# A change to a kernel

A Trainium2 kernel in raw Bass. Each change is traced through the code before it is run; then its result is given, and at the end why.

## The inputs

From the reference program:

~~~python
kernel_name = 'mk_xattn_ffn_d2_seqx_r4_88db03'
~~~

The reference program's inputs, by name, type and shape:

~~~text
x: float32 [8, 512, 256]
ctx_1024: float32 [8, 512, 256]
mask_BxS2_bf1: bool [8, 512]
L0_xattn_Wq: float32 [256, 256]
L0_xattn_bq: float32 [256]
L0_xattn_Wk: float32 [256, 256]
L0_xattn_bk: float32 [256]
L0_xattn_Wv: float32 [256, 256]
L0_xattn_bv: float32 [256]
L0_xattn_Wo: float32 [256, 256]
L0_xattn_bo: float32 [256]
L0_ffn_gate_w: float32 [16, 256]
L0_ffn_e_bias: float32 [16]
L0_ffn_gate_proj: float32 [16, 128, 256]
L0_ffn_up_proj: float32 [16, 128, 256]
L0_ffn_down_proj: float32 [16, 256, 128]
L0_ffn_shared_gate_w: float32 [128, 256]
L0_ffn_shared_up_w: float32 [128, 256]
L0_ffn_shared_down_w: float32 [256, 128]
L1_xattn_gm: float32 [256]
L1_xattn_bm: float32 [256]
L1_xattn_gl: float32 [256]
L1_xattn_bl: float32 [256]
L1_xattn_Wq: float32 [256, 1024]
L1_xattn_Wk: float32 [256, 1024]
L1_xattn_Wv: float32 [256, 1024]
L1_xattn_Wo: float32 [1024, 256]
L1_ffn_gate_w: float32 [8, 256]
L1_ffn_w_gate: float32 [8, 256, 352]
L1_ffn_w_up: float32 [8, 256, 352]
L1_ffn_w_down: float32 [8, 352, 256]
L1_ffn_sw_gate: float32 [256, 704]
L1_ffn_sw_up: float32 [256, 704]
L1_ffn_sw_down: float32 [704, 256]
~~~

## The kernel

This version passes the check below. Parts that the changes do not touch are left out, as marked.

~~~python
from contextlib import ExitStack
import concourse.bass as bass
from concourse import mybir
P = 128
B, S, D = 8, 512, 256
TPB = S // P
NT = B * TPB
DC = D // P
EPS = 1e-5
H0 = 16
HD0 = D // H0
STRIDE = 16
KPH = S // STRIDE
SCALE0 = HD0 ** -0.5
E0, G0, I0 = 16, 4, 128
PG0 = E0 // G0
TOPG0, TOPK0 = 2, 4
N0 = E0 + 1
H1, HD1 = 16, 64
INNER = H1 * HD1
KEYS = 2 * S
NKT = KEYS // P
SCALE1 = HD1 ** -0.5
NPAIR = H1 // 2
NQUAD = H1 // 4
MASKED = 1.0e30
# ... lines 27 to 30 left out
ROUTE_SCALE = 2.5
# ... lines 32 to 34 left out
ALU = mybir.AluOpType
ACT = mybir.ActivationFunctionType
AX = mybir.AxisListType
HI, LO = 0, 1
PASSES = [(LO, HI), (HI, LO), (HI, HI)]
class Counted:
    def __init__(self, sem, base=0):
        self.sem, self.base, self.n = sem, base, 0
    def done(self, instruction, by=1):
        instruction.then_inc(self.sem, by)
        self.n += by
        return self.base + self.n
    def now(self):
        return self.base + self.n
def scope(nc, ctx):
    def sb(name, shape, dt=F32):
        return ctx.enter_context(nc.sbuf_tensor(name, shape, dt))
    def ps(name, shape, dt=F32):
        return ctx.enter_context(nc.psum_tensor(name, shape, dt))
    def sem(name):
        return ctx.enter_context(nc.semaphore(name))
    return sb, ps, sem
def ln_sems(sem, tag):
    return {n: sem(f"{tag}_{n}") for n in ("stats", "cleared", "moments", "var", "sd", "rstd", "xhat")}
LN_STATS, LN_ONE = TPB, 1
# ... lines 60 to 75 left out
def ln_scalar(act, s, n, ve):
    act.wait_ge(s["var"], n + 1)
    act.activation(ve[:, :], ve[:, :], ACT.Sqrt).then_inc(s["sd"], 1)
def layer0_attention(nc, io, res, ident):
    with ExitStack() as ctx:
        sb, ps, sem = scope(nc, ctx)
        xT = sb("a_xT", [P, DC, B * S])
        cT = sb("a_cT", [P, DC, B * S])
        with ExitStack() as inner:
# ... lines 85 to 98 left out
            with nc.Block() as block:
                @block.sync
                def _(sp):
                    with sp.Fori(0, B // 2) as i:
                        for k in range(2):
                            b = 2 * i + k
                            sp.wait_ge(x_out, b + 1)
                            sp.dma_start(res[:, bass.ds(b * TPB, TPB), :],
                                         io["x"][bass.ds(b, 1)].rearrange("b (t p) d -> p (b t) d", p=P)
                                         ).then_inc(x_in[k], 16)
                @block.gpsimd
                def _(pool):
                    with pool.Fori(0, B // 2) as i:
                        for k in range(2):
                            b = 2 * i + k
                            pool.wait_ge(c_out, b + 1)
                            for t in range(TPB):
                                hpt = P // KPH
                                pool.dma_start(cin[:, k, t, :],
                                               io["ctx"][bass.ds(b, 1)].rearrange(
                                                   "b (j h) d -> (b h) j d", h=STRIDE)[t * hpt:(t + 1) * hpt]
                                               ).then_inc(c_in[k], 16)
                @block.vector
                def _(dve):
                    for k in range(2):
                        dve.memset(ahead[:, k:k + 1], 0.0).then_inc(x_out, 1)
                    with dve.Fori(0, B // 2) as i:
                        for k in range(2):
                            b = 2 * i + k
                            dve.wait_ge(x_in[k], 16 * i + 16)
                            ln_vector(dve, ls, b, lambda t: res[:, bass.ds(b * TPB + t, 1), :].rearrange(
                                "p a d -> p (a d)"), st, mv, ve, rs, lambda t: xh[:, k, t, :])
                            dve.wait_ge(x_turned, b + 1)
                            dve.tensor_copy(xT[:, :, bass.ds(b * S, S)], px[k][:, :, :]).then_inc(x_out, 1)
                @block.scalar
                def _(act):
                    for k in range(2):
                        act.copy(ahead[:, 2 + k:3 + k], ident[:, 0:1]).then_inc(c_out, 1)
                    with act.Fori(0, B // 2) as i:
                        for k in range(2):
                            b = 2 * i + k
                            ln_scalar(act, ls, b, ve)
                            act.wait_ge(c_turned, b + 1)
                            act.copy(cT[:, :, bass.ds(b * S, S)], pc[k][:, :, :]).then_inc(c_out, 1)
                @block.tensor
                def _(pe):
# ... lines 145 to 161 left out
        with ExitStack() as inner:
# ... lines 163 to 167 left out
            KT = sb2("a_KT", [P, DC, S // 2])
            VT = sb2("a_VT", [P, DC, S // 2])
            QT = sb2("a_QT", [P, DC, S])
# ... lines 171 to 173 left out
            PT = sb2("a_PT", [P, 4, S])
            OT = sb2("a_OT", [P, DC, S])
# ... lines 176 to 190 left out
            with nc.Block() as block:
                @block.sync
                def _(sp):
                    for n in "qkvo":
                        sp.dma_start(w[n][:, :, :], io[f"w{n}0"]).then_inc(w_in, 16)
                    for n in "qkv":
                        sp.dma_start(bias[n][:, :], io[f"b{n}0"]).then_inc(w_in, 16)
                    sp.dma_start(bo[:, :], io["bo0"].partition_broadcast(P)).then_inc(w_in, 16)
                @block.gpsimd
                def _(pool):
                    for k, (free, n) in enumerate(((v_ready, 2), (o_ready, 2), (y_added, 2), (p_ready, 1),
                                                   (shifted, 1), (s_done, 1), (vk_turned, 1), (pv_done, 1))):
                        pool.memset(ahead[:, k:k + 1], 0.0).then_inc(free, n)
                    pool.memset(own[:, :], 1.0).then_inc(own_ready, 1)
                    pool.wait_ge(own_ready, 1)
                    v = own[:, :].rearrange("p (h j) -> p h j", j=KPH)
                    pool.affine_select(out=v, in_=v, compare_op=ALU.is_ge, fill=0.0, base=0,
                                       pattern=[[-HD0, H0 // 2], [0, KPH]], channel_multiplier=1).then_inc(own_ready, 1)
                    pool.wait_ge(own_ready, 2)
                    pool.affine_select(out=v, in_=v, compare_op=ALU.is_ge, fill=0.0, base=HD0 - 1,
                                       pattern=[[HD0, H0 // 2], [0, KPH]], channel_multiplier=-1).then_inc(own_ready, 1)
                @block.tensor
                def _(pe):
                    pe.wait_ge(w_in, 128)
                    with pe.Fori(0, B) as b:
                        pe.wait_ge(v_ready, b * 2 + 2)
# ... lines 217 to 236 left out
                        def scores(qt):
                            if qt == 0:
                                pe.wait_ge(k_ready, b * 2 + 2)
                                pe.wait_ge(q_ready, b * 2 + 2)
                                pe.wait_ge(y_added, b * 2 + 2)
                            else:
                                pe.wait_ge(shifted, b * TPB + qt)
                            for c in range(DC):
                                last = pe.matmul(pS[:, qt % 2, c * 256:(c + 1) * 256],
                                                 QT[:, c, qt * P:(qt + 1) * P], KT[:, c, :], start=True, stop=True)
                            last.then_inc(s_done, 1)
# ... lines 248 to 277 left out
                def _(dve):
                    dve.wait_ge(w_in, 128)
                    dve.wait_ge(own_ready, 3)
                    with dve.Fori(0, B) as b:
# ... lines 282 to 298 left out
                            def heads(a):
                                return a.rearrange("p (h j) -> p h j", j=KPH)
                            def each(a):
                                return a.rearrange("p (h o) -> p h o", o=1).to_broadcast([P, H0, KPH])
# ... lines 303 to 333 left out
                def _(act):
                    with act.Fori(0, B) as b:
                        act.wait_ge(vk_turned, b + 2)
                        act.wait_ge(pv_done, 2 * b + 1)
                        act.copy(Vk[:, :, :].rearrange("p a d -> p (a d)"), pT[:, 0, :]).then_inc(vk_ready, 1)
                        for qt in range(TPB):
                            n = b * TPB + qt + 1
# ... lines 341 to 346 left out
def moe_routes(nc, io, res, ident, XH, Wt, tag, E, route):
    with ExitStack() as ctx:
        sb, ps, sem = scope(nc, ctx)
# ... lines 350 to 352 left out
        st = sb(f"{tag}_st", [P, TPB, 6])
# ... lines 354 to 363 left out
        with nc.Block() as block:
            @block.sync
            def _(sp):
                sp.dma_start(gate[:, :, :], io[f"{tag}_gate"]).then_inc(gate_in, 16)
                r["sync"](sp)
            @block.vector
            def _(dve):
                with dve.Fori(0, B // 2) as i:
                    for k in range(2):
                        b = 2 * i + k
                        ln_vector(dve, ls, b, lambda t: res[:, bass.ds(b * TPB + t, 1), :].rearrange(
                            "p a d -> p (a d)"), st, mv, ve, rs, lambda t: xh[:, k, t, :])
                        dve.wait_ge(x_copied, b + 3)
                        dve.tensor_copy(XH[:, HI, :, bass.ds(b * S, S)], xs[:, k, :, :]).then_inc(hi_done, 1)
                r["vector"](dve)
            @block.gpsimd
            def _(pool):
                for k in range(2):
                    pool.memset(ahead[:, k:k + 1], 0.0).then_inc(lo_done, 1)
                with pool.Fori(0, B // 2) as i:
                    for k in range(2):
                        b = 2 * i + k
                        pool.wait_ge(hi_done, b + 1)
                        for c in range(DC):
                            ins = pool.tensor_tensor(XH[:, LO, c, bass.ds(b * S, S)], xs[:, k, c, :],
                                                     XH[:, HI, c, bass.ds(b * S, S)].bitcast(F32), ALU.subtract)
                        ins.then_inc(lo_done, 1)
                r["gpsimd"](pool)
            @block.scalar
            def _(act):
                for k in range(2):
                    act.copy(ahead[:, 2 + k:3 + k], ident[:, 0:1]).then_inc(x_copied, 1)
                with act.Fori(0, B // 2) as i:
                    for k in range(2):
                        b = 2 * i + k
                        ln_scalar(act, ls, b, ve)
                        act.wait_ge(turned, b + 1)
                        act.wait_ge(lo_done, b + 1)
                        act.wait_ge(logits_done, b + 1)
                        act.copy(xs[:, k, :, :], px[k][:, :, :]).then_inc(x_copied, 1)
                r["scalar"](act)
            @block.tensor
# ... lines 406 to 427 left out
def over(a, n, axis):
    if axis == "last":
        return a.rearrange("p (m o) -> p m o", o=1).to_broadcast([P, a.shape[1], n])
    return a.rearrange("p (o m) -> p o m", o=1).to_broadcast([P, n, a.shape[1]])
# ... lines 432 to 466 left out
def make_before(pool, before, E, s):
    pool.memset(before[:, :, :], 1.0).then_inc(s, 1)
    pool.wait_ge(s, 1)
    pool.affine_select(out=before[:, :, :], in_=before[:, :, :], compare_op=ALU.is_ge, fill=0.0, base=-1,
                       pattern=[[1, E], [-1, E]], channel_multiplier=0).then_inc(s, 1)
# ... lines 472 to 478 left out
    before = sb(f"{tag}_before", [P, E0, E0])
    bias_in, before_done, scored, steps = (sem(f"{tag}_{n}") for n in ("bias_in", "before_done", "scored", "steps"))
    def sync(sp):
        sp.dma_start(ebias[:, :], io["ebias"].partition_broadcast(P)).then_inc(bias_in, 16)
    def gpsimd(pool):
        make_before(pool, before, E0, before_done)
    def scalar(act):
        act.wait_ge(logits_done, B + 2)
        act.activation(sg[:, :], pl[:, :, :].rearrange("p t e -> p (t e)"), ACT.Sigmoid).then_inc(scored, 1)
# ... lines 488 to 509 left out
def moe_experts(nc, io, res, ident, XH, Wt, tag, NX, F):
    fch = [(f, min(P, F - f)) for f in range(0, F, P)]
    NF = len(fch)
    UPE = B * NF
    GU = 2 * DC * F
    whole = F // P
    nsplit = 2 if F % P else 1
    AHEAD = 2
    with ExitStack() as ctx:
        sb, ps, sem = scope(nc, ctx)
# ... lines 520 to 533 left out
        NW = 1 + nsplit
        LOADS = 2 + (nsplit - 1)
        def gu_view(w, g, k):
            return w[(g * DC + k) * F:(g * DC + k + 1) * F]
        def pieces(e2):
            k = e2 % 2
            yield Wgu[k][:, :, :], raw_gu[:, :], P
            if whole:
                yield (Wd[k][:, :, 0:whole, :].rearrange("p a f d -> p a (f d)"),
                       raw_d[:, 0:whole, :].rearrange("p f d -> p (f d)"), P)
            if F % P:
                yield Wd[k][0:F % P, :, whole, :], raw_d[0:F % P, whole, :], F % P
        def segments():
            tail = NX % 2 or 2
            return (NX - tail) // 2, tail
        loops, tail = segments()
        def for_units(eng, emit):
            with eng.Fori(0, loops) as i:
                for j in range(2):
                    for u in range(UPE):
                        emit(2 * i + j, j, u, False)
            for j in range(tail):
                for u in range(UPE):
                    emit(NX - tail + j, j, u, j == tail - 1 and u == UPE - 1)
        with nc.Block() as block:
            @block.sync
            def _(sp):
                def load(e, first=False):
                    if not first:
                        sp.wait_ge(w_lo, NW * e)
                    sp.dma_start(raw_gu[:, :], io[f"{tag}_gu"][bass.ds(e, 1)].rearrange("a p n -> (a p) n")
                                 ).then_inc(raw_in, 16)
                    if whole:
                        sp.dma_start(raw_d[:, 0:whole, :], io[f"{tag}_d"][bass.ds(e, 1), 0:whole * P].rearrange(
                            "a (f p) d -> p (a f) d", p=P)).then_inc(raw_in, 16)
                    if F % P:
                        sp.dma_start(raw_d[0:F % P, whole:whole + 1, :], io[f"{tag}_d"][
                            bass.ds(e, 1), whole * P:F].rearrange("a p d -> p a d")).then_inc(raw_in, 16)
                load(0, True)
                with sp.Fori(1, NX) as e:
                    load(e)
            def next_pair(e, j, u):
                return (e + 1, (j + 1) % 2, 0) if u == UPE - 1 else (e, j, u + 1)
            @block.tensor
            def _(pe):
                def gate_up(e, j, u):
                    n, f = divmod(u, NF)
                    f0, fw = fch[f]
                    U = e * UPE + u
# ... lines 583 to 594 left out
                def down(e, j, u):
                    n, f = divmod(u, NF)
                    f0, fw = fch[f]
                    U = e * UPE + u
# ... lines 599 to 613 left out
                def emit(e, j, u, last):
                    if not last:
                        gate_up(*next_pair(e, j, u))
                    down(e, j, u)
                for_units(pe, emit)
            @block.scalar
            def _(act):
                def split(e, j):
                    act.wait_ge(raw_in, 16 * LOADS * (e + 1))
                    act.wait_ge(d_done, e * UPE - UPE + AHEAD if not isinstance(e, int) or e > 1 else AHEAD)
                    for out, raw, rows in pieces(j):
                        act.copy(out[:, HI, :], raw).then_inc(w_hi, 1)
                split(0, 0)
                def emit(e, j, u, last):
                    n, f = divmod(u, NF)
                    fw = fch[f][1]
                    U = e * UPE + u
                    act.wait_ge(gu_done, U + 1)
                    act.wait_ge(mult_done, U + 1)
                    act.activation(sl[0:fw, u % 2, :], pG[u % 2][0:fw, :], ACT.Silu).then_inc(silu_done, 1)
                    act.wait_ge(mult_done, U + 1 + AHEAD)
                    act.wait_ge(d_done, U + 1)
                    act.copy(hs[0:fw, u % 2, HI, :], hf[0:fw, u % 2, :]).then_inc(hi_done, 1)
                    if u == 1 and not (isinstance(e, int) and e == NX - 1):
                        split(e + 1, (j + 1) % 2)
                for_units(act, emit)
            @block.gpsimd
            def _(pool):
                for k in range(AHEAD):
                    pool.memset(ahead[:, k:k + 1], 0.0).then_inc(lo_done, 1)
                def split(e, j):
                    for m, (out, raw, rows) in enumerate(pieces(j)):
                        pool.wait_ge(w_hi, NW * e + m + 1)
                        pool.tensor_tensor(out[:, LO, :], raw, out[:, HI, :].bitcast(F32), ALU.subtract
                                           ).then_inc(w_lo, 1)
                split(0, 0)
                def emit(e, j, u, last):
                    n, f = divmod(u, NF)
                    fw = fch[f][1]
                    U = e * UPE + u
                    pool.wait_ge(hi_done, U + 1)
                    pool.tensor_tensor(hs[0:fw, u % 2, LO, :], hf[0:fw, u % 2, :],
                                       hs[0:fw, u % 2, HI, :].bitcast(F32), ALU.subtract).then_inc(lo_done, 1)
                    if u == 1 and not (isinstance(e, int) and e == NX - 1):
                        split(e + 1, (j + 1) % 2)
                for_units(pool, emit)
            @block.vector
            def _(dve):
# ... lines 662 to 665 left out
                def mult(e, j, u):
                    n, f = divmod(u, NF)
                    fw = fch[f][1]
                    U = e * UPE + u
                    dve.wait_ge(silu_done, U + 1)
                    dve.wait_ge(lo_done, U + 1)
                    dve.tensor_tensor(hf[0:fw, u % 2, :], sl[0:fw, u % 2, :], pU[u % 2][0:fw, :], ALU.mult
                                      ).then_inc(mult_done, 1)
                def add(e, n):
                    dve.wait_ge(d_done, e * UPE + NF * (n + 1) + AHEAD)
                    dve.wait_ge(added, TPB * (e * B + n) + 2 * TPB)
                    for t in range(TPB):
                        tile = n * TPB + t
                        dve.scalar_tensor_tensor(res[:, tile, :], pY[n % 2][:, t, :], Wt[:, tile, bass.ds(e, 1)],
                                                 res[:, tile, :], ALU.mult, ALU.add).then_inc(added, 1)
                mult(0, 0, 0)
                def emit(e, j, u, last):
                    if not last:
                        mult(*next_pair(e, j, u))
                    if u % NF == NF - 1:
                        add(e, u // NF)
                for_units(dve, emit)
def layer0_ffn(nc, io, res, ident):
    with ExitStack() as ctx:
        sb, ps, sem = scope(nc, ctx)
        Wt = sb("m0_Wt", [P, NT, N0])
        XH = sb("m0_XH", [P, 2, DC, B * S], F32R)
        moe_routes(nc, io, res, ident, XH, Wt, "m0", E0, route0)
        moe_experts(nc, io, res, ident, XH, Wt, "e0", N0, I0)
# ... lines 695 to 698 left out
    before = sb(f"{tag}_before", [P, E1, E1])
    before_done, shifted, exp_done, steps = (sem(f"{tag}_{n}") for n in ("before_done", "shifted", "exp_done", "steps"))
    def sync(sp):
        pass
    def gpsimd(pool):
        make_before(pool, before, E1, before_done)
    def scalar(act):
        act.wait_ge(shifted, 1)
        act.activation(lg[:, :], lg[:, :], ACT.Exp).then_inc(exp_done, 1)
# ... lines 708 to 725 left out
def layer1_ffn(nc, io, res, ident):
    with ExitStack() as ctx:
        sb, ps, sem = scope(nc, ctx)
        Wt = sb("m1_Wt", [P, NT, N1])
        XH = sb("m1_XH", [P, 2, DC, B * S], F32R)
        moe_routes(nc, io, res, ident, XH, Wt, "m1", E1, route1)
        moe_experts(nc, io, res, ident, XH, Wt, "e1", N1, F1)
def layer1_keys_in(nc, io, res, ident, kv, wsp, mb):
    with ExitStack() as ctx:
        sb, ps, sem = scope(nc, ctx)
# ... lines 736 to 757 left out
        with nc.Block() as block:
# ... lines 759 to 779 left out
            def _(pool):
# ... lines 781 to 786 left out
                pool.wait_ge(m_ready, 2)
                pool.dma_start(mb, mrow[:, :].bitcast(F32)).then_inc(m_out, 16)
                pool.wait_ge(w_in, 48)
                for q in range(NQUAD):
                    pool.wait_ge(wq_hi, q + 1)
# ... lines 792 to 801 left out
            def _(act):
                for m, n in enumerate("kvq"):
                    act.dma_start(wr[:, m, :, :], io[f"w{n}1"]).then_inc(w_in, 16)
                with act.Fori(0, B) as b:
                    ln_scalar(act, lsc, b, vev[0])
                    ln_scalar(act, lsl, 2 * b, vev[1])
                    ln_scalar(act, lsl, 2 * b + 1, vev[1])
                    for m in range(2):
                        act.wait_ge(y_done, DC * (2 * b + m + 1) + 2 * DC)
                        act.wait_ge(kv_out[m], 16 * b + 16)
                        act.copy(ys[:, m, HI, :, :], yf[:, m, :, :]).then_inc(y_hi, 1)
                act.wait_ge(w_in, 48)
                for q in range(NQUAD):
                    if q:
# ... lines 816 to 845 left out
            def _(pe):
                with pe.Fori(0, B // 2) as i:
                    for k in range(2):
                        b = 2 * i + k
                        for m, done in enumerate((TPB * (b + 1), TPB * (2 * b + 2))):
                            pe.wait_ge((lsc, lsl)[m]["xhat"], done)
                            pe.wait_ge(y_done, DC * (2 * b + m + 1))
                            for t in range(TPB):
                                for c in range(DC):
                                    last = pe.transpose(px[m][:, c, t * P:(t + 1) * P],
                                                        xh[m][:, k, t, c * P:(c + 1) * P], ident[:, :])
                            last.then_inc(turned, 1)
WHOLE = (
# ... lines 859 to 862 left out
SHARED = ("K0", "K1", "Q", "V0", "V1", "V2", "V3", "den", "Y0", "Y1")
class Step:
    def __init__(self, g, parity, half, b=None, batch_half=None, off=None):
        self.g, self.parity, self.by2, self.b, self.batch_half, self.off = g, parity, half, b, batch_half, off
NSTEP = B * NPAIR
def misc_uses(g0, parity):
    last = isinstance(g0, int) and g0 >= NSTEP - 1
    return [u for u in WHOLE[parity] if u in SHARED and not (g0 == 0 and u[0] in "dY")
            and not (last and u[0] in "KQV")]
PROLOGUE = ["K0", "K1", "Q", "V0", "V1", "V2", "V3"]
def use_before(st):
    if isinstance(st.g, int):
        if st.g == -1:
            return 0
        if st.g == 0:
            return len(PROLOGUE)
        if st.g == NSTEP:
            return 8 * (NSTEP - 1) + 2 + 3
    return 8 * st.g + (2 if st.parity else 4)
def uses_of(st):
    if isinstance(st.g, int):
        if st.g == -1:
            return PROLOGUE
        if st.g in (0, NSTEP - 1, NSTEP):
            return misc_uses(st.g, st.parity)
    return misc_uses(None, st.parity)
def use(st, name):
    return use_before(st) + uses_of(st).index(name) + 1
def order(st):
    if isinstance(st.g, int) and st.g == -1:
        return [(u, 0) for u in PROLOGUE] + [("S", c) for c in range(4 * TPB)] + [("N", 0)]
    uses = uses_of(st)
    epilogue = isinstance(st.g, int) and st.g == NSTEP
    out = []
    for u in WHOLE[st.parity]:
# ... lines 898 to 912 left out
def for_steps(eng, emit, unroll_halves=False):
    emit(Step(-1, 1, None))
    emit(Step(0, 0, 0, 0, 0, 0))
    def four(b, h):
        for off in range(1, 5):
            emit(Step(8 * b + 4 * h + off, off % 2, 4 * b + 2 * h + off // 2, b, h, off))
    with eng.Fori(0, B - 1) as b:
        if unroll_halves:
            four(b, 0)
            four(b, 1)
        else:
            with eng.Fori(0, 2) as h:
                four(b, h)
    four(B - 1, 0)
    for off in range(1, 4):
        emit(Step(NSTEP - 4 + off, off % 2, NSTEP // 2 - 2 + off // 2, B - 1, 1, off))
    emit(Step(NSTEP, 0, NSTEP // 2, B - 1, 1, 4))
def layer1_pairs(nc, io, res, ident, kv_d, wsp, mb):
    with ExitStack() as ctx:
        sb, ps, sem = scope(nc, ctx)
        kv = sb("d_kv", [P, 2, DC, KEYS], F32R)
        W = [sb(f"d_W{k}", [P, 2, 3, DC, 256], F32R) for k in range(2)]
        K1, K2 = ([[sb(f"d_{n}{j}{h}", [P, KEYS], F32R) for h in range(2)] for j in range(2)] for n in ("K1", "K2"))
        Q0, Q1, Q2 = ([[sb(f"d_{n}{j}{h}", [P, S], F32R) for h in range(2)] for j in range(2)]
                      for n in ("Q0", "Q1", "Q2"))
        V = [sb(f"d_V{k}", [P, NKT, 256]) for k in range(2)]
        pr = sb("d_pr", [P, 4, 2, S])
        acc = sb("d_acc", [P, 2, 2, S])
        osb = sb("d_osb", [P, 2, S])
        rb = sb("d_rb", [P, S])
        OT = sb("d_OT", [P, 2, S])
        Wo = sb("d_Wo", [P, NPAIR, D])
        nm2 = sb("d_nm2", [P, 2, 8, 2])
        nm = sb("d_nm", [P, 2, 8])
        ones = sb("d_ones", [P, HD1])
        onerow = sb("d_onerow", [1, KEYS], F32R)
        ahead = sb("d_ahead", [P, 8])
        pT = [ps(f"d_pT{k}", [P, 2, S]) for k in range(2)]
        pS = ps("d_pS", [P, 2, S])
        pO = ps("d_pO", [P, S])
        pm = ps("d_pm", [P, S])
        (set_up, set_rows, wo_in, kv_in, misc_done, misc_read, k_hi, q_hi, s_done, max_done, m_done, m_copied,
         st_done, exp_done, pv_done, acc_done, o_copied, ot_done, r_done) = (sem("d_" + n) for n in (
             "set_up set_rows wo_in kv_in misc_done misc_read k_hi q_hi s_done max_done m_done m_copied st_done "
             "exp_done pv_done acc_done o_copied ot_done r_done").split())
        w_in = [sem(f"d_w_in{k}") for k in range(2)]
        copies = [sem(f"d_copies{k}") for k in range(2)]
        own = (slice(0, HD1), slice(HD1, P))
        other = (slice(HD1, P), slice(0, HD1))
        row0 = (HD1, 0)
        NCOPY = 16 * 8
        PT = 4
        tiles = {h: h for h in range(2)}
        def pair(st):
            if isinstance(st.g, int) and st.g == -1:
                return 0, 0, 0
            return (st.parity + 1) % 2, st.g + 1, st.by2 + (1 if st.parity else 0)
        with nc.Block() as block:
            @block.sync
            def _(sp):
                sp.dma_start(kv[:, :, :, :].bitcast(F32), kv_d[0]).then_inc(kv_in, 16)
                for k in range(2):
                    sp.dma_start(W[k][:, :, :, :, :].bitcast(F32), wsp[k]).then_inc(w_in[k], 16)
                sp.dma_start(Wo[:, :, :], io["wo1"]).then_inc(wo_in, 16)
                sp.wait_ge(set_up, 14)
                for j in range(2):
                    for h in range(2):
                        sp.dma_start(K2[j][h][row0[h]:row0[h] + 1, :].bitcast(F32), onerow[:, :].bitcast(F32)).then_inc(set_rows, 16)
                        for q in (Q0, Q2):
                            sp.dma_start(q[j][h][row0[h] + 1:row0[h] + 2, :].bitcast(F32), onerow[:, 0:S].bitcast(F32)).then_inc(set_rows, 16)
                sp.wait_ge(set_rows, 12 * 16)
                def emit(st):
                    j, gp, by2 = pair(st)
                    first = isinstance(st.g, int) and st.g == -1
                    for what, _ in order(st):
                        if what == "K1":
                            if first or st.off == 0:
                                bb = 0
                            elif st.batch_half == 1 and st.off == 3:
                                bb = st.b + 1
                            elif st.batch_half == 1 and st.off == 4:
                                bb = st.b + 1
                            else:
                                bb = st.b
                            sp.wait_ge(k_hi, 4 * gp + 4)
                            for h in range(2):
                                sp.dma_start(K2[j][h][own[h], :].bitcast(F32), K1[j][h][own[h], :].bitcast(F32)).then_inc(copies[j], 16)
                                sp.dma_start(K2[j][h][row0[h] + 1:row0[h] + 2, :].bitcast(F32),
                                             mb[bass.ds(bb, 1), :]).then_inc(copies[j], 16)
                        if what == "Q":
                            sp.wait_ge(q_hi, 2 * gp + 2)
                            for h in range(2):
                                for q, rows in ((Q1, other), (Q0, own)):
                                    sp.dma_start(q[j][h][rows[h], :].bitcast(F32), Q1[j][h][own[h], :].bitcast(F32)).then_inc(copies[j], 16)
                            if not first and not st.parity and st.off:
                                k = 1 if st.off == 2 else 0
                                nq = (2 * st.batch_half + (3 if st.off == 2 else 4)) % NQUAD
                                sp.wait_ge(misc_done, use(st, "Q"))
                                if not (isinstance(st.g, int) and st.g >= NSTEP - 4 + 2):
                                    sp.dma_start(W[k][:, :, :, :, :].bitcast(F32), wsp[nq]).then_inc(w_in[k], 16)
                                if st.batch_half == 1 and st.off == 2 and not isinstance(st.b, int):
                                    sp.dma_start(kv[:, :, :, :].bitcast(F32), kv_d[bass.ds(st.b + 1, 1)].rearrange(
                                        "b p a c n -> (b p) a c n")).then_inc(kv_in, 16)
                            if not first and st.off == 0:
                                sp.wait_ge(misc_done, use(st, "Q"))
                                sp.dma_start(W[0][:, :, :, :, :].bitcast(F32), wsp[2]).then_inc(w_in[0], 16)
                for_steps(sp, emit, unroll_halves=True)
            @block.tensor
            def _(pe):
                pe.wait_ge(set_rows, 12 * 16)
                pe.wait_ge(set_up, 14)
                pe.wait_ge(wo_in, 16)
                def emit(st):
                    first = isinstance(st.g, int) and st.g == -1
                    j, gp, by2 = pair(st)
                    nq = 0 if first else (gp_quad := None)
                    names = uses_of(st)
                    T = None if first else NKT * st.g
                    q = st.parity
                    def bank(name):
                        n = use(st, name)
                        if not (isinstance(n, int) and n == 1):
                            pe.wait_ge(misc_read, n - 1)
                    if first or st.off == 0:
                        wk = 0
                    else:
                        wk = {1: 1, 2: 1, 3: 0, 4: 0}[st.off]
                    def project(w, i):
                        for c in range(DC):
                            for n, (wp, xp) in enumerate(PASSES):
                                last = pe.matmul(pm[:, :], W[wk][:, wp, w, c, j * P:(j + 1) * P],
                                                 kv[:, xp, c, i * S:(i + 1) * S], start=(c == 0 and n == 0),
                                                 stop=(c == DC - 1 and n == len(PASSES) - 1))
                        last.then_inc(misc_done, 1)
                    def outputs(par, s, tt, vb):
                        pe.wait_ge(exp_done, tt + 1 + 2)
                        for h in range(2):
                            last = pe.matmul(pO[own[h], :], V[vb][:, s, par * P + h * HD1:par * P + (h + 1) * HD1],
                                             pr[:, s % PT, h, :], start=(s == 0), stop=(s == NKT - 1),
                                             skip_group_check=True)
                        last.then_inc(pv_done, 1)
                    if not first:
                        vb_now = {0: 0, 1: 0, 2: 1, 3: 1, 4: 0}[st.off]
                    for what, n in order(st):
                        if what in ("K0", "K1"):
                            bank(what)
                            if what == "K0":
                                if first:
                                    pe.wait_ge(kv_in, 16)
                                    pe.wait_ge(w_in[0], 16)
                                elif st.off in (1, 3):
                                    pe.wait_ge(w_in[wk], 16 * (st.by2 // 2 + 1) if isinstance(st.by2, int) else
                                               16 * (2 * st.b + st.batch_half) + (16 if st.off == 1 else 32))
                                    if st.off == 3:
                                        pe.wait_ge(kv_in, 16 * (st.b + st.batch_half + 1))
                            project(0, n if False else int(what[1]))
                        elif what == "Q":
                            bank(what)
                            project(2, 1)
                        elif what[0] == "V":
                            i = int(what[1])
                            bank(what)
                            for t in range(2):
                                kt = 2 * i + t
                                for c in range(DC):
                                    for m, (xp, wp) in enumerate(PASSES):
                                        last = pe.matmul(pm[:, t * 256:(t + 1) * 256],
                                                         kv[:, xp, c, kt * P:(kt + 1) * P], W[wk][:, wp, 1, c, :],
                                                         start=(c == 0 and m == 0),
                                                         stop=(c == DC - 1 and m == len(PASSES) - 1))
                            last.then_inc(misc_done, 1)
                        elif what == "S":
                            m, (h, qt) = n % 2, divmod(n // 2, TPB)
                            if n == 0:
                                pe.wait_ge(copies[j], NCOPY * (by2 + 1))
                                if not first:
                                    pe.wait_ge(m_copied, 2 * gp)
                            if n > 1:
                                pe.wait_ge(max_done, 17 * gp + n - 1)
                            pe.matmul(pS[:, m, :], Q0[j][h][:, qt * P:(qt + 1) * P],
                                      K2[j][h][:, m * S:(m + 1) * S], start=True, stop=True).then_inc(s_done, 1)
                        elif what == "M":
                            pe.wait_ge(max_done, 17 * st.g + 17)
                            for h in range(2):
                                for qt in range(TPB):
                                    last = pe.matmul(pS[row0[h]:row0[h] + 1, 0, qt * P:(qt + 1) * P],
                                                     nm[:, q, h * TPB + qt:h * TPB + qt + 1], ident[:, :],
                                                     start=True, stop=True)
                            last.then_inc(m_done, 1)
                        elif what == "ST":
                            s = n
                            if s == 0:
                                pe.wait_ge(m_copied, 2 * st.g + 2)
                                prev = Step(-1, 1, None) if isinstance(st.g, int) and st.g == 0 else (
                                    Step(0, 0, 0) if isinstance(st.g, int) and st.g == 1 else
                                    Step(st.g - 1, 1 - st.parity, None))
                                pe.wait_ge(misc_read, use(prev, "Q"))
                            pe.wait_ge(exp_done, T + s + 1)
                            for h in range(2):
                                pe.matmul(pT[s % 2][:, h, :], K1[q][h][:, s * P:(s + 1) * P], Q1[q][h][:, :],
                                          start=True, stop=False)
                                last = pe.matmul(pT[s % 2][:, h, :], K2[q][h][:, s * P:(s + 1) * P], Q2[q][h][:, :],
                                                 start=False, stop=True)
                            last.then_inc(st_done, 1)
# ... lines 1117 to 1120 left out
                        elif what == "den":
                            bank(what)
                            pe.wait_ge(acc_done, 7 * st.g + 7)
                            for h in range(2):
                                last = pe.matmul(pm[own[h], :], ones[:, :], acc[:, 1 - q, h, :],
                                                 start=True, stop=True, skip_group_check=True)
                            last.then_inc(misc_done, 1)
                        elif what[0] == "Y":
                            i = int(what[1])
                            bank(what)
                            pe.wait_ge(ot_done, st.g + 2)
                            wo = Wo[:, bass.ds(4 * st.batch_half + st.off - 1, 1), :].rearrange("p a d -> p (a d)")
                            for t in range(2):
                                tt = 2 * i + t
# ... lines 1135 to 1137 left out
                for_steps(pe, emit)
            @block.scalar
            def _(act):
                for k in range(2):
                    act.copy(ahead[:, k:k + 1], ident[:, 0:1]).then_inc(exp_done, 1)
                act.copy(ahead[:, 2:3], ident[:, 0:1]).then_inc(o_copied, 1)
                def emit(st):
                    first = isinstance(st.g, int) and st.g == -1
                    j, gp, by2 = pair(st)
                    q = st.parity
                    for what, n in order(st):
                        if what in ("K0", "K1"):
                            i = int(what[1])
                            act.wait_ge(misc_done, use(st, what))
                            if not (isinstance(st.g, int) and st.g <= 0):
                                act.wait_ge(st_done, NKT * st.g)
                            for h in range(2):
                                act.copy(K1[j][h][own[h], i * S:(i + 1) * S], pm[own[h], :]).then_inc(k_hi, 1)
                        elif what == "Q":
                            act.wait_ge(misc_done, use(st, what))
                            for h in range(2):
                                act.mul(Q1[j][h][own[h], :], pm[own[h], :], SCALE1).then_inc(q_hi, 1)
                        elif what[0] == "V":
                            i = int(what[1])
                            vb = 0 if first else {1: 1, 3: 0}[st.off]
                            act.wait_ge(misc_done, use(st, what))
                            if not first:
                                act.wait_ge(pv_done, NKT * st.g + PT)
                            act.copy(V[vb][:, 2 * i:2 * i + 2, :].rearrange("p a n -> p (a n)"), pm[:, :]
                                     ).then_inc(misc_read, 1)
                        elif what == "M":
                            act.wait_ge(m_done, st.g + 1)
                            act.copy(Q2[q][0][row0[0]:row0[0] + 1, :], pS[row0[0]:row0[0] + 1, 0, :]
                                     ).then_inc(m_copied, 1)
                        elif what == "den":
                            act.wait_ge(misc_done, use(st, what))
                            act.wait_ge(ot_done, st.g + 1)
                            act.copy(rb[:, :], pm[:, :]).then_inc(misc_read, 1)
                        elif what == "ST":
                            T = NKT * st.g + n
                            act.wait_ge(st_done, T + 1)
                            act.wait_ge(pv_done, T + 1)
                            act.wait_ge(acc_done, 7 * st.g + 7 + (n - 3 if n < 4 else max(n - 4, 1)))
                            act.activation(pr[:, n % PT, :, :], pT[n % 2][:, :, :], ACT.Exp).then_inc(exp_done, 1)
                        elif what == "O":
                            act.wait_ge(pv_done, NKT * st.g + NKT + PT)
                            act.wait_ge(ot_done, st.g + 1)
                            act.copy(osb[:, q, :], pO[:, :]).then_inc(o_copied, 1)
                for_steps(act, emit)
            @block.vector
            def _(dve):
                for k in range(2):
                    dve.memset(ahead[:, 3 + k:4 + k], 0.0).then_inc(ot_done, 1)
                def emit(st):
                    j, gp, by2 = pair(st)
                    q = st.parity
                    for what, n in order(st):
                        if what in ("K0", "K1"):
                            i = int(what[1])
                            for h in range(2):
                                dve.wait_ge(k_hi, 4 * gp + 2 * i + h + 1)
                                ins = dve.tensor_tensor(K1[j][h][other[h], i * S:(i + 1) * S], pm[own[h], :],
                                                        K1[j][h][own[h], i * S:(i + 1) * S].bitcast(F32),
                                                        ALU.subtract)
                            ins.then_inc(misc_read, 1)
                        elif what == "Q":
                            for h in range(2):
                                dve.wait_ge(q_hi, 2 * gp + h + 1)
                                ins = dve.scalar_tensor_tensor(Q2[j][h][own[h], :], pm[own[h], :], SCALE1,
                                                               Q1[j][h][own[h], :].bitcast(F32), ALU.mult,
                                                               ALU.subtract)
                            ins.then_inc(misc_read, 1)
                        elif what == "S":
                            dve.wait_ge(s_done, 16 * gp + n + 1)
                            dve.tensor_reduce(nm2[:, j, n // 2, n % 2:n % 2 + 1], pS[:, n % 2, :], AX.X,
                                              ALU.max, negate=True).then_inc(max_done, 1)
                        elif what == "N":
                            dve.wait_ge(max_done, 17 * gp + 16)
                            dve.tensor_tensor(nm[:, j, :], nm2[:, j, :, 0], nm2[:, j, :, 1], ALU.min
                                              ).then_inc(max_done, 1)
# ... lines 1218 to 1239 left out
            def _(pool):
# ... lines 1241 to 1248 left out
                def emit(st):
# ... lines 1250 to 1252 left out
                    for s in range(1, NKT):
                        T = NKT * st.g + s
# ... lines 1255 to 1265 left out
def layer1_attention(nc, io, res, ident):
    kv = nc.dram_tensor("kv_split", (B, P, 2, DC, KEYS), F32, kind="Internal").ap()
    wsp = nc.dram_tensor("w_split", (NQUAD, P, 2, 3, DC, 256), F32, kind="Internal").ap()
    mb = nc.dram_tensor("mask_bias", (B, KEYS), F32, kind="Internal").ap()
    layer1_keys_in(nc, io, res, ident, kv, wsp, mb)
    layer1_pairs(nc, io, res, ident, kv, wsp, mb)
PHASES = [layer0_attention, layer0_ffn, layer1_attention, layer1_ffn]
def network(nc, io, out):
    with ExitStack() as ctx:
        sb, ps, sem = scope(nc, ctx)
# ... lines 1276 to 1281 left out
            def _(pool):
                pool.memset(ident[:, :], 0.0).then_inc(id_ready, 1)
                pool.wait_ge(id_ready, 1)
                pool.affine_select(out=ident[:, :], in_=ident[:, :], compare_op=ALU.not_equal, fill=1.0, base=0,
                                   pattern=[[-1, P]], channel_multiplier=1).then_inc(id_ready, 1)
# ... lines 1287 to 1290 left out
            def _(sp):
                sp.dma_start(out.rearrange("b (t p) d -> p (b t) d", p=P), res[:, :, :]).then_inc(stored, 16)
                sp.wait_ge(stored, 16)
def _rows(a):
    return a.reshape(-1, P, a.shape[-1]).transpose(1, 0, 2)
def _gate_up(np, parts):
    out = []
    for ws in parts:
        w = np.concatenate(ws).transpose(0, 2, 1)
        out.append(w.reshape(w.shape[0], DC, P, -1).transpose(0, 2, 1, 3).reshape(w.shape[0], P, -1))
    return np.concatenate(out, axis=2)
def _widths(w):
    return w.reshape(D, NS1, F1).transpose(1, 2, 0)
# ... lines 1304 to 1326 left out
def kernel(**inputs):
# ... lines 1328 to 1333 left out
    for name, a in laid_out(_np, {k: _np.asarray(v) for k, v in inputs.items()}).items():
        arrays[f"in_{name}_dram"] = a
        io[name] = nc.dram_tensor(f"in_{name}_dram", a.shape, _mybir.dt.from_np(a.dtype), kind="ExternalInput").ap()
    out = nc.dram_tensor("out_0_dram", (B, S, D), F32, kind="ExternalOutput").ap()
# ... lines 1338 to 1341 left out
~~~

## The check

Each version is built for the chip and then run in the instruction-level simulator with its race detector on. The run must end, and the outputs must be finite and agree with the reference within bounds. A version can fail by a data race, a semaphore race, a deadlock, NaN or inf, wrong values, a read of memory that it has not written, or a refusal by the build. The simulator fills memory that was never written with NaN and refuses most reads of bytes that still belong to an earlier tile.

## Change 1, to the kernel above

~~~diff
--- before.py
+++ after.py
@@ -956,11 +956,12 @@
              "set_up set_rows wo_in kv_in misc_done misc_read k_hi q_hi s_done max_done m_done m_copied st_done "
              "exp_done pv_done acc_done o_copied ot_done r_done").split())
         w_in = [sem(f"d_w_in{k}") for k in range(2)]
-        copies = [sem(f"d_copies{k}") for k in range(2)]
+        mask_in = [sem(f"d_mask_in{k}") for k in range(2)]
+        copied = sem("d_copied")
         own = (slice(0, HD1), slice(HD1, P))
         other = (slice(HD1, P), slice(0, HD1))
         row0 = (HD1, 0)
-        NCOPY = 16 * 8
+        NCOPY = 6
         PT = 4
         tiles = {h: h for h in range(2)}
         def pair(st):
@@ -996,14 +997,9 @@
                                 bb = st.b
                             sp.wait_ge(k_hi, 4 * gp + 4)
                             for h in range(2):
-                                sp.dma_start(K2[j][h][own[h], :].bitcast(F32), K1[j][h][own[h], :].bitcast(F32)).then_inc(copies[j], 16)
                                 sp.dma_start(K2[j][h][row0[h] + 1:row0[h] + 2, :].bitcast(F32),
-                                             mb[bass.ds(bb, 1), :]).then_inc(copies[j], 16)
+                                             mb[bass.ds(bb, 1), :]).then_inc(mask_in[j], 16)
                         if what == "Q":
-                            sp.wait_ge(q_hi, 2 * gp + 2)
-                            for h in range(2):
-                                for q, rows in ((Q1, other), (Q0, own)):
-                                    sp.dma_start(q[j][h][rows[h], :].bitcast(F32), Q1[j][h][own[h], :].bitcast(F32)).then_inc(copies[j], 16)
                             if not first and not st.parity and st.off:
                                 k = 1 if st.off == 2 else 0
                                 nq = (2 * st.batch_half + (3 if st.off == 2 else 4)) % NQUAD
@@ -1061,8 +1057,7 @@
                                     pe.wait_ge(kv_in, 16)
                                     pe.wait_ge(w_in[0], 16)
                                 elif st.off in (1, 3):
-                                    pe.wait_ge(w_in[wk], 16 * (st.by2 // 2 + 1) if isinstance(st.by2, int) else
-                                               16 * (2 * st.b + st.batch_half) + (16 if st.off == 1 else 32))
+                                    pe.wait_ge(w_in[wk], 16 * (2 * st.b + st.batch_half) + (16 if st.off == 1 else 32))
                                     if st.off == 3:
                                         pe.wait_ge(kv_in, 16 * (st.b + st.batch_half + 1))
                             project(0, n if False else int(what[1]))
@@ -1084,7 +1079,8 @@
                         elif what == "S":
                             m, (h, qt) = n % 2, divmod(n // 2, TPB)
                             if n == 0:
-                                pe.wait_ge(copies[j], NCOPY * (by2 + 1))
+                                pe.wait_ge(copied, NCOPY * gp + NCOPY)
+                                pe.wait_ge(mask_in[j], 32 * by2 + 32)
                                 if not first:
                                     pe.wait_ge(m_copied, 2 * gp)
                             if n > 1:
@@ -1153,10 +1149,18 @@
                                 act.wait_ge(st_done, NKT * st.g)
                             for h in range(2):
                                 act.copy(K1[j][h][own[h], i * S:(i + 1) * S], pm[own[h], :]).then_inc(k_hi, 1)
+                            if i:
+                                for h in range(2):
+                                    act.wait_ge(k_hi, 4 * gp + 3 + h)
+                                    act.copy(K2[j][h][own[h], :], K1[j][h][own[h], :].bitcast(F32)).then_inc(copied, 1)
                         elif what == "Q":
                             act.wait_ge(misc_done, use(st, what))
                             for h in range(2):
                                 act.mul(Q1[j][h][own[h], :], pm[own[h], :], SCALE1).then_inc(q_hi, 1)
+                            for q_, rows in ((Q0, own), (Q1, other)):
+                                for h in range(2):
+                                    act.wait_ge(q_hi, 2 * gp + h + 1)
+                                    act.copy(q_[j][h][rows[h], :], Q1[j][h][own[h], :].bitcast(F32)).then_inc(copied, 1)
                         elif what[0] == "V":
                             i = int(what[1])
                             vb = 0 if first else {1: 1, 3: 0}[st.off]
~~~

### Trace

**Step 1. The hunks.**
- Hunk 1: `copies[0..1]` give way to `mask_in[0..1]` and one `copied`; `NCOPY` goes from 128 to 6.
- Hunk 2 (sync): the K1→K2 DMAs, the Q1→Q1/Q0 DMAs and `sp.wait_ge(q_hi, ...)` go; the two mask-row DMAs increment `mask_in[j]`.
- Hunk 3 (tensor): the `w_in[wk]` wait loses its `isinstance(st.by2, int)` arm.
- Hunk 4 (tensor, "S", n == 0): waits on `copied` and `mask_in[j]` replace the `copies[j]` wait.
- Hunk 5 (scalar): two copies K1→K2 after "K1", four copies from `Q1[own]` into `Q0[own]` and `Q1[other]` after "Q", each +1 on `copied`.

**Step 2. The `w_in` arm.** Do both forms agree where `by2` is an int? That is `four(B-1, 0)` and the tail.
- b=7, h=0, off=1: by2=28; old 16·15=240; new 16·14+16=240.
- h=0, off=3: by2=29; old 240; new 224+32=256. These differ.
- h=1, off=1: by2=30; old 256; new 16·15+16=256.
- h=1, off=3: by2=31; old 256; new 272, if "K0" is emitted. At g=63 `misc_uses` drops names starting with K, Q, V, so `use` has no "K0" and the wait is never emitted.

Count `w_in[0]` for g=59. Initial load: 1. `off == 0` load at g=0: 2. `k = 0` at off=4, twice per batch for b=0..6: 14 more, the last at g=56. Total 16 loads = 256. The next is at g=60. So 256 is reached before g=59 and equals the full count. With this, W[0] loaded at g=56 is covered, which the old 240 did not name. `w_in[1]`: 1, plus off=2 loads 14, plus g=58 = 16 loads = 256 for g=61; at g=57, 15 loads = 240. All values are met exactly.

**Step 3. The `copied` count.** Six increments per projecting step. Prologue gp=0: PE waits 6. g=0, gp=1: 12. g=30, gp=31: 192. g=62, gp=63: 384, with 64 projecting steps × 6 = 384. Could the next step's increments fill the count? All come from ScalarE, whose queue the Trainium skill's "PSUM — Partial Sum Buffer" calls strict FIFO. ACT's "K" of the next step waits on `misc_done` at that step's use, which PE produces only after passing this wait, provided "S" of a step shares the step with its "K1" and "Q". The prologue order shows that, and the old `copies` wait needed the same placement. At the moment of the wait only these 6·(gp+1) increments can exist. `WHOLE` and part of `order` are left out.

**Step 4. The `mask_in` count.** Two DMAs, 32 per use of slot j. `pair` gives: prologue j=0, by2=0, wait 32 on `mask_in[0]`; g=0 j=1, by2=0, 32 on `mask_in[1]`; g=1 j=0, by2=0+1, 64; g=2 j=1, by2=1, 64. The wait is the full total of both DMAs. The next use of that slot waits `k_hi >= 4*gp+4` for gp+2, which follows PE's projection two steps on, after this wait. No early fill arises.

**Step 5. ACT reads of K1.** `K1[j][h][own[h], :]` spans 1024 columns. Columns 0:512 are written with increments 4gp+1, 4gp+2, columns 512:1024 with 4gp+3, 4gp+4. `act.wait_ge(k_hi, 4 * gp + 3 + h)` covers both halves of head h. For gp=0: h=0 waits 3, h=1 waits 4. DVE writes `K1[other[h]]` meanwhile, disjoint partitions, and only reads `K1[own[h]]`. Closed by that wait.

**Step 6. ACT write of K2[own].** Earlier readers are PE "S" at step g−2 and "ST" at step g−1 (parity g−1 equals j). `act.wait_ge(st_done, NKT * st.g)` stands before the copies and covers all "ST" through step g−1; matmuls complete in program order, so the "S" before them is done too. The mask row is `row0[h]+1`: 65 for h=0 (own 0:64), 1 for h=1 (own 64:128), outside the ACT rows. The start-up writes: `sp.wait_ge(set_rows, 192)` covers rows outside `own`. The `set_up` memsets are left out; ACT's copies follow `misc_done`, which PE raises after `pe.wait_ge(set_up, 14)`.

**Step 7. ACT copies of Q.** `act.wait_ge(q_hi, 2 * gp + h + 1)` orders each read after its `act.mul`. Targets:
- `Q0[j][h][own]`: last read by "S" at step g−2, finished before PE's "Q" projection that `misc_done` reports.
- `Q1[j][h][other]`: last read by "ST" of step g−1. The "Q" projection at step g comes later on PE, and the `misc_done` wait orders it.
- DVE reads `Q1[own]` and writes `Q2[own]`; neither meets a write of these copies.
- Readers: "S" in the same step waits on `copied`; "ST" at g+1 reads `Q1[q][h][:, :]` later in PE's stream than that wait.

**Step 8. Operand legality.** Outputs are F32R tiles written by `act.copy` from an F32 view; the source already holds rounded values, so the copy leaves them as the DMA did. The `Q1[other]` copy moves partitions 0:64 to 64:128 and back. Each operand has its own start address, with partitions from dim 0 and one channel count of 64, as the Trainium skill's "SBUF — State Buffer" describes; starts 0 and 64 are quadrant-aligned. Source and target share a tensor on disjoint partitions. Whether the builder accepts a shifted ScalarE output, the Trainium skill does not say; the encoding leaves room for it. The free size 1024 is under 64K.

**Step 9. Waits that left with the sync block.** `sp.wait_ge(q_hi, ...)` guarded the Q DMAs. The W and kv reloads after it keep `sp.wait_ge(misc_done, use(st, "Q"))`, which covers PE's reads of W and kv up to that projection. The `k_hi` wait remains for the mask row, and through ACT's `st_done` wait it orders the write after the earlier reads of K2.

**Step 10. A cycle through ACT?** The new ACT waits are on ACT's own earlier increments. PE's "S" wait now needs ACT to pass "Q". The old wait needed the same point, through `q_hi` and the DMAs. The copies follow at once without a further foreign wait, so no new edge closes a loop. In the prologue ACT runs K0, K1, Q, V0..V3 and PE reaches "S" after V3, with `copied` at 6. Semaphores rise by one in number; no buffer is added.

**Step 11. Weighing.** The counts on `copied`, `mask_in` and `w_in` match their increments at first, middle and last steps. The riskiest new access is the ACT write of `K2[j][h][own[h], :]` over rows that the previous step's "ST" reads, closed by `act.wait_ge(st_done, NKT * st.g)`; its reader is held by `pe.wait_ge(copied, NCOPY * gp + NCOPY)`. The remaining exposure is a build refusal of the partition-shifting F32R copy, which no printed line shows. The forecast is a pass.

Verdict before the run: it passes the check (chance of passing: 82 in 100).

### Result

The version passed the check.

## Why change 1 passed

A near version failed with a data race:

~~~text
RaceCondition: Single-core race (core 0)
READ(d_W0) without proper synchronization with prior op WRITE(d_W0) that updates d_w_in0 to 256, but this READ only waited on d_w_in0 >= 240. The prior op is SDMA packets on HWDGE queue of SP (qSPDynamicHW) engines 0,1,2,3,4,5,6,7,8,9,10,11,12,13,14,15 (#270 on engine 0).
Prior Instruction I-3828 :  SP DMACopy wait:S[d_misc_done]>=R[SP_tmp_3825] out=[dt.float32@d_W0_set:[[3072, 128], [1, 3072]]] in=[dt.float32@w_split_set+786432:[[3072, 128], [1, 3072]]] queue=qSPDynamicHW mode=Copy oob_is_err=True cce_op=AluOpType.bypass single_packet=False ant_dge_precooked=True  update:S[d_w_in0]+=16
[cut]
~~~

From that version to this one:

~~~diff
--- before.py
+++ after.py
@@ -1058,6 +1058,5 @@
                                     pe.wait_ge(w_in[0], 16)
                                 elif st.off in (1, 3):
-                                    pe.wait_ge(w_in[wk], 16 * (st.by2 // 2 + 1) if isinstance(st.by2, int) else
-                                               16 * (2 * st.b + st.batch_half) + (16 if st.off == 1 else 32))
+                                    pe.wait_ge(w_in[wk], 16 * (2 * st.b + st.batch_half) + (16 if st.off == 1 else 32))
                                     if st.off == 3:
                                         pe.wait_ge(kv_in, 16 * (st.b + st.batch_half + 1))
~~~

The weak point is PE's read of `W[0]` at g=59 (b=7, `batch_half`=0, off=3), outside the loop, where `by2`=29 is an int. `w_in[0]` has 16 loads by then: the first, the `st.off == 0` load, and 14 at off=4, the last at g=56. The rule, from the message and the code: unless another wait already covers the g=56 load, the read must wait for 16·16=256. The kept form gives 16·14+32=256; the removed arm gave `16 * (st.by2 // 2 + 1)`=240.

The message names this pair: the read of `d_W0` waited on `d_w_in0 >= 240`, against I-3828, which raises it to 256. Offset 786432 is 2·128·3072, so `wsp[2]`, the `nq` of g=56.

The short arm also stands in the kernel before the change, which passes. There `pe.wait_ge(copies[j], ...)` likely protected it (not run): those 64-partition DMAs followed the load on SP's queue. The Trainium skill's "DMA: Bandwidth & Descriptors" states that each engine's semaphore write lands after that engine's earlier writes, and that a DMA on fewer engines says nothing about the rest. With those copies moved to ScalarE, the only DMAs issued after the g=56 load that PE waits on before g=59 are the one-row mask DMAs, and the message shows they did not order the load.

The new copies are held by their `k_hi`, `q_hi`, `st_done` and `misc_done` waits, and their reader by `copied`.

The trace in hindsight. Step 2 decided it: 240 against 256 at g=59, with 16 loads counted, matches the message. It left open why 240 had passed before. Step 9 did not list the ordering of the `W[0]` load that likely left with the `copies` wait. Step 11 ranked the `K2` write as riskiest, while the near run points at `w_in[0]`.

Steps 2, 3, 7, 9 and 10 leaned on the left-out `WHOLE` and `order`, step 6 on the left-out `set_up` memsets. Step 8's "already holds rounded values" was a guess. The result settles that the build accepts the partition-shifting `act.copy` and that the simulator's values agree; the chip is not run.

To carry over. When DMA copies move to a compute engine, recount the waits on the other DMAs of that queue against their load totals, in the int-indexed tail steps as well as the loop, since a wait on the removed DMAs may have been covering a short count.
